# A change to a kernel

A Trainium2 kernel in raw Bass. Each change is traced through the code before it is run; then its result is given, and at the end why.

## The inputs

From the reference program:

~~~python
kernel_name = 'mk_conv_attn_hybrid_d2_conv_nchw128_a9adb0'
~~~

The reference program's inputs, by name, type and shape:

~~~text
x: float32 [2, 128, 48, 48]
L0_conv_Wx: float32 [128, 128]
L0_conv_bx: float32 [128]
L0_conv_Wp: float32 [128, 128]
L0_conv_bp: float32 [128]
L0_conv_f_conv_w: float32 [64, 4]
L0_conv_f_conv_b: float32 [64]
L0_conv_f_Wd: float32 [64, 64]
L0_conv_f_bd: float32 [64]
L0_conv_f_WB: float32 [64, 64]
L0_conv_f_WC: float32 [64, 64]
L0_conv_f_Alog: float32 [64, 64]
L0_conv_f_D: float32 [64]
L0_conv_r_conv_w: float32 [64, 4]
L0_conv_r_conv_b: float32 [64]
L0_conv_r_Wd: float32 [64, 64]
L0_conv_r_bd: float32 [64]
L0_conv_r_WB: float32 [64, 64]
L0_conv_r_WC: float32 [64, 64]
L0_conv_r_Alog: float32 [64, 64]
L0_conv_r_D: float32 [64]
L1_attn_w_qkv: float32 [128, 3072]
L1_attn_w_out: float32 [1024, 128]
L1_attn_b_out: float32 [128]
L1_ffn_router_w: float32 [128, 8]
L1_ffn_router_b: float32 [8]
L1_ffn_expert_w: float32 [8, 128, 128]
L1_ffn_expert_b: float32 [8, 128]
~~~

## The kernel

This version passes the check below. Parts that the changes do not touch are left out, as marked.

~~~python
from contextlib import ExitStack
import concourse.bass as bass
from concourse import mybir
ALU = mybir.AluOpType
ACT = mybir.ActivationFunctionType
AX = mybir.AxisListType
F32 = mybir.dt.float32
F16 = mybir.dt.float16
BF16 = mybir.dt.bfloat16
ds = bass.ds
P = 128
NB = 2
L = 48 * 48
NT = L // P
TT = NB * NT
W = 384
NC = L // W
D2 = P // 2
NS = 64
TAPS = 4
NG = 4
GS = NS // NG
NPAIR = NS // 2
H = 8
E = 8
SCALE = float(P) ** -0.5
BANK = 512
class Mem:
    def __init__(self, nc, ctx):
        self.nc, self.ctx = nc, ctx
    def sb(self, name, shape, dt=F32):
        return self.ctx.enter_context(self.nc.sbuf_tensor(name, shape, dt))
    def ps(self, name, shape, dt=F32):
        return self.ctx.enter_context(self.nc.psum_tensor(name, shape, dt))
    def sem(self, name):
        return self.ctx.enter_context(self.nc.semaphore(name))
def load_phase(nc, m, dram, sbuf):
    loaded = m.sem("loaded")
    n = len(sbuf)
    with nc.Block() as block:
        @block.sync
        def _(sp):
            for name in sbuf:
                sp.dma_start(sbuf[name][:], dram[name]).then_inc(loaded, 16)
            sp.wait_ge(loaded, 16 * n)
def stem_phase(nc, m, s):
    xin, u, xt, delta, dx = s["xin"], s["u"], s["xt"], s["delta"], s["dx"]
    par, ident = s["par"], s["ident"]
    bx, cb, bd, dd = (par[:, k:k + 1] for k in (0, 1, 2, 3))
    taps = [par[:, 4 + k:5 + k] for k in range(TAPS)]
    xg = delta
    stats = m.sb("gn_stats", [P, NB, NC, 6])
    mv = m.sb("gn_mv", [P, NB, 2])
    moments = m.sb("gn_moments", [P, NB, 2])
    group = m.sb("gn_group", [P, NB, 2])
    gvar = m.sb("gn_var", [P, NB])
    rstd = m.sb("gn_rstd", [P, NB])
    eps = m.sb("gn_eps", [P, 1])
    gps = m.ps("gn_ps", [P, BANK])
    proj = m.ps("proj_ps", [P, 4, BANK])
    dve = m.sem("stem_dve")
    stats_in = m.sem("moments_ready")
    group_ps = m.sem("group_ready")
    var_in = m.sem("gvar_ready")
    std_in = m.sem("gstd_ready")
    xg_in = m.sem("xg_ready")
    u_ps = m.sem("u_ps_ready")
    u_in = m.sem("u_ready")
    v_in = m.sem("conv_ready")
# ... lines 70 to 76 left out
    const_in = m.sem("stem_const")
    with nc.Block() as block:
        @block.vector
        def _(v):
            count = 0
            def link(ins):
                nonlocal count
                count += 1
                ins.then_inc(dve, 1)
                v.wait_ge(dve, count)
            nc.vector.memset(eps[:], 1e-5).then_inc(const_in, 1)
            nc.vector.memset(u[:, :, 0:TAPS - 1], 0.0)
            nc.vector.memset(s["state"][:], 0.0)
            for b in range(NB):
                for c in range(NC):
                    last = nc.vector.bn_stats(stats[:, b, c, :], xin[:, b, c * W:(c + 1) * W])
            link(last)
            for b in range(NB):
                last = nc.vector.bn_aggr(mv[:, b, :], stats[:, b, :, :])
            link(last)
            nc.vector.tensor_copy(moments[:, :, 0], mv[:, :, 0])
            link(nc.vector.tensor_tensor(moments[:, :, 1], mv[:, :, 0], mv[:, :, 0], ALU.mult))
            nc.vector.tensor_tensor(moments[:, :, 1], moments[:, :, 1], mv[:, :, 1],
                                    ALU.add).then_inc(stats_in, 1)
            v.wait_ge(group_ps, 1)
            link(nc.vector.tensor_copy(group[:], gps[:, 0:2 * NB].rearrange("p (b k) -> p b k", b=NB)))
            link(nc.vector.tensor_tensor(gvar[:], group[:, :, 0], group[:, :, 0], ALU.mult))
            nc.vector.tensor_tensor(gvar[:], group[:, :, 1], gvar[:], ALU.subtract).then_inc(var_in, 1)
            v.wait_ge(std_in, 1)
            link(nc.vector.reciprocal(rstd[:], gvar[:]))
            for b in range(NB):
                nc.vector.tensor_scalar(xg[:, b, :], xin[:, b, :], group[:, b, 0:1], rstd[:, b:b + 1],
                                        ALU.subtract, ALU.mult).then_inc(xg_in, 1)
            for b in range(NB):
                v.wait_ge(u_in, 2 * NC * (b + 1))
                link(nc.vector.tensor_scalar(xt[:, b, :], u[:, b, 0:L], taps[0], cb, ALU.mult, ALU.add))
                for k in range(1, TAPS):
                    ins = nc.vector.scalar_tensor_tensor(out=xt[:, b, :], in0=u[:, b, k:k + L], scalar=taps[k],
                                                         in1=xt[:, b, :], op0=ALU.mult, op1=ALU.add)
                    if k < TAPS - 1:
                        link(ins)
                ins.then_inc(v_in, 1)
            for b in range(NB):
                v.wait_ge(z_exp, b + 1)
                scr = s["scratch"][:, b, :]
                link(nc.vector.tensor_scalar(scr, dx[:, b, :], 1.0, None, ALU.add))
                nc.vector.scalar_tensor_tensor(out=dx[:, b, :], in0=scr, scalar=1.0, in1=dx[:, b, :],
                                               op0=ALU.subtract, op1=ALU.subtract).then_inc(u1_in, 1)
                v.wait_ge(u1_in, b + 1)
                link(nc.vector.tensor_tensor(delta[:, b, :], delta[:, b, :], dx[:, b, :], ALU.subtract))
                v.wait_ge(ln_in, b + 1)
                link(nc.vector.tensor_tensor(delta[:, b, :], delta[:, b, :], scr, ALU.add))
                link(nc.vector.tensor_tensor(dx[:, b, :], delta[:, b, :], xt[:, b, :], ALU.mult))
        @block.tensor
        def _(pe):
            pe.wait_ge(stats_in, 1)
            nc.tensor.matmul(gps[:, 0:2 * NB], s["gavg"][:], moments[:].rearrange("p b k -> p (b k)"),
                             start=True, stop=True).then_inc(group_ps, 1)
            for b in range(NB):
                pe.wait_ge(xg_in, b + 1)
                for c in range(NC):
                    k = b * NC + c
                    if k >= 4:
                        pe.wait_ge(u_in, 2 * (k - 3))
                    nc.tensor.matmul(proj[:, k % 4, 0:W], s["wxT"][:], xg[:, b, c * W:(c + 1) * W],
                                     start=True, stop=True).then_inc(u_ps, 1)
            for b in range(NB):
                pe.wait_ge(xt_in, b + 1)
                for c in range(NC):
                    k = b * NC + c
                    if k < 4:
                        pe.wait_ge(u_in, 2 * NB * NC)
                    else:
                        pe.wait_ge(z_used, k - 3)
                    nc.tensor.matmul(proj[:, k % 4, 0:W], s["wd"][:], xt[:, b, c * W:(c + 1) * W],
                                     start=True, stop=True).then_inc(z_ps, 1)
        @block.scalar
        def _(act):
            act.wait_ge(const_in, 1)
            act.wait_ge(var_in, 1)
            nc.scalar.activation(gvar[:], gvar[:], ACT.Sqrt, bias=eps[:]).then_inc(std_in, 1)
            for b in range(NB):
                for c in range(NC):
                    k = b * NC + c
                    act.wait_ge(u_ps, k + 1)
                    lo = TAPS - 1 + c * W
                    nc.scalar.activation(u[0:D2, b, lo:lo + W], proj[0:D2, k % 4, 0:W], ACT.Identity,
                                         bias=bx[0:D2]).then_inc(u_in, 1)
                    hi = TAPS - 1 + L - 1 - c * W
                    nc.scalar.activation(u[D2:P, b, hi - W + 1:hi + 1][:, ::-1], proj[D2:P, k % 4, 0:W],
                                         ACT.Identity, bias=bx[D2:P]).then_inc(u_in, 1)
            for b in range(NB):
                act.wait_ge(v_in, b + 1)
                nc.scalar.activation(xt[:, b, :], xt[:, b, :], ACT.Silu).then_inc(xt_in, 1)
            for b in range(NB):
                act.wait_ge(xt_in, b + 1)
                for c in range(NC):
                    k = b * NC + c
                    act.wait_ge(z_ps, k + 1)
                    cols = slice(c * W, (c + 1) * W)
                    nc.scalar.activation(dx[:, b, cols], proj[:, k % 4, 0:W], ACT.Abs,
                                         bias=bd).then_inc(z_abs, 1)
                    nc.scalar.activation(delta[:, b, cols], proj[:, k % 4, 0:W], ACT.Relu,
                                         bias=bd).then_inc(z_used, 1)
                act.wait_ge(z_abs, NC * (b + 1))
                nc.scalar.activation(dx[:, b, :], dx[:, b, :], ACT.Exp, scale=-1.0).then_inc(z_exp, 1)
            for b in range(NB):
                act.wait_ge(u1_in, b + 1)
                nc.scalar.activation(s["scratch"][:, b, :], s["scratch"][:, b, :], ACT.Ln).then_inc(ln_in, 1)
            nc.scalar.activation(s["alog"][:], s["alog"][:], ACT.Exp).then_inc(const_in, 1)
            act.wait_ge(const_in, 2)
            nc.scalar.mul(s["aneg"][:], s["alog"][:], -1.0)
        @block.gpsimd
        def _(pool):
            nc.gpsimd.tensor_scalar(s["dd"][:], ident[:], dd, None, ALU.mult)
            nc.gpsimd.tensor_copy(s["sel"][:], s["sel32"][:])
def split_phase(nc, m, s, b):
    xt, parts = s["xt"], s["parts"]
    ps = m.ps(f"bc_ps{b}", [P, 4, 2, BANK])
    rest = m.sb(f"bc_rest{b}", [P, 4, 2, W])
    ps_ready = m.sem(f"bc_ps_ready{b}")
    first = m.sem(f"first_part{b}")
    rest_in = m.sem(f"rest_ready{b}")
    second = m.sem(f"second_part{b}")
    third = m.sem(f"third_part{b}")
    jobs = [(g, c) for g in range(2 * NG) for c in range(0, NC, 2)]
    def out(g, c, rows):
        return parts[rows, g, c * W:(c + 2) * W].rearrange("p (j w) -> p j w", j=2)
    with nc.Block() as block:
        @block.tensor
        def _(pe):
            for k, (g, c) in enumerate(jobs):
                if k >= 4:
                    pe.wait_ge(rest_in, k - 3)
                for j in range(2):
                    mm = nc.tensor.matmul(ps[:, k % 4, j, 0:W], s["bcw"][:, g, :],
                                          xt[:, b, (c + j) * W:(c + j + 1) * W], start=True, stop=True)
                mm.then_inc(ps_ready, 1)
        @block.scalar
        def _(act):
            for k, (g, c) in enumerate(jobs):
                act.wait_ge(ps_ready, k + 1)
                nc.scalar.copy(out(g, c, slice(0, P)), ps[:, k % 4, :, 0:W]).then_inc(first, 1)
                if k >= 1:
                    g1, c1 = jobs[k - 1]
                    act.wait_ge(rest_in, k)
                    nc.scalar.copy(out(g1, c1, slice(D2, P)), rest[D2:P, (k - 1) % 4]).then_inc(second, 1)
            act.wait_ge(rest_in, len(jobs))
            nc.scalar.copy(out(*jobs[-1], slice(D2, P)), rest[D2:P, (len(jobs) - 1) % 4]).then_inc(second, 1)
        @block.vector
        def _(v):
            for k, (g, c) in enumerate(jobs):
                v.wait_ge(first, k + 1)
                if k >= 4:
                    v.wait_ge(third, k - 3)
                nc.vector.tensor_tensor(rest[D2:P, k % 4], ps[D2:P, k % 4, :, 0:W], out(g, c, slice(D2, P)),
                                        ALU.subtract).then_inc(rest_in, 1)
        @block.gpsimd
        def _(pool):
            rows = slice(96, P)
            for k, (g, c) in enumerate(jobs):
                pool.wait_ge(second, k + 1)
                nc.gpsimd.tensor_tensor(out(g, c, rows), rest[rows, k % 4], out(g, c, rows),
                                        ALU.subtract).then_inc(third, 1)
def scan_phase(nc, m, s, b):
    xt, delta, dx, u = s["xt"], s["delta"], s["dx"], s["u"]
    parts, sel, aneg, state = s["parts"], s["sel"], s["aneg"], s["state"]
    bps = m.ps(f"b_ps{b}", [P, 2, BANK])
    cps = m.ps(f"c_ps{b}", [P, 2, BANK])
    da = m.ps(f"da_ps{b}", [P, 2, BANK])
    yps = m.ps(f"y_ps{b}", [P, BANK])
    dbx = m.sb(f"dbx{b}", [P, 2, 2, W])
    hh = m.sb(f"h{b}", [P, 2, 2, W])
    csb = m.sb(f"c_sb{b}", [P, 2, 2, W])
    prod = m.sb(f"ch{b}", [P, 2, 2, W])
    names = ("b_ready", "c_ready", "c_copied", "da_ready", "dbx_ready", "scanned", "prod_ready",
             "state_saved", "summed", "y_taken")
    (b_ready, c_ready, c_copied, da_ready, dbx_ready, scanned, prod_ready,
     state_saved, summed, y_taken) = (m.sem(f"{n}{b}") for n in names)
    last_pair = NC * NPAIR - 1
    def pairs(engine, step):
        for c in range(NC):
            head = 1 if c else 3
            for q in range(head):
                step(c, q, q % 2, c * NPAIR + q)
            with engine.Fori(head // 2, NPAIR // 2 - 2) as k:
                q = 2 * k + 1
                step(c, q, 1, c * NPAIR + q)
                step(c, q + 1, 0, c * NPAIR + q + 1)
            for q in range(NPAIR - 3, NPAIR):
                step(c, q, q % 2, c * NPAIR + q)
    with nc.Block() as block:
        @block.tensor
        def _(pe):
            def broadcast(c, q, n, base, ps, used, ready):
                if not (isinstance(n, int) and n < 1):
                    pe.wait_ge(used, n)
                if isinstance(q, int):
                    c, q = (c + 1, q - NPAIR) if q >= NPAIR else (c, q)
                    g, i = q // (GS // 2), q % (GS // 2)
                    rhs = parts[:, base + g, c * W:(c + 1) * W]
                    lhs = [sel[:, (2 * i + j) * P:(2 * i + j + 1) * P] for j in range(2)]
                else:
                    g, i = q // (GS // 2), q % (GS // 2)
                    flat = parts[:].rearrange("p g l -> p (g l)")
                    rhs = flat[:, ds(g * L + (base * L + c * W), W)]
                    lhs = [sel[:, ds(i * (2 * P) + j * P, P)] for j in range(2)]
                for j in range(2):
                    mm = nc.tensor.matmul(ps[:, j, 0:W], lhs[j], rhs, start=True, stop=True)
                mm.then_inc(ready, 1)
            def broadcast_b(c, q, n):
                if not (isinstance(n, int) and n > last_pair):
                    broadcast(c, q, n, 0, bps, dbx_ready, b_ready)
            def broadcast_c(c, q, n):
                if not (isinstance(n, int) and n > last_pair):
                    broadcast(c, q, n, NG, cps, c_copied, c_ready)
            def add(par, n, closes=False):
                pe.wait_ge(prod_ready, n + 1)
                for j in range(2):
                    mm = nc.tensor.matmul(yps[:, 0:W], s["ident"][:], prod[:, par, j, :],
                                          start=False, stop=closes and j == 1)
                mm.then_inc(summed, 1)
            def step(c, q, par, n):
                first = isinstance(q, int) and q == 0
                broadcast_c(c, q + 1, n + 1)
                broadcast_b(c, q + 2, n + 2)
                if first:
                    if c >= 1:
                        add(1 - par, n - 1, closes=True)
                        pe.wait_ge(y_taken, 2 * c)
                    nc.tensor.matmul(yps[:, 0:W], s["dd"][:], xt[:, b, c * W:(c + 1) * W],
                                     start=True, stop=False)
                else:
                    add(1 - par, n - 1)
            broadcast_b(0, 0, 0)
            broadcast_c(0, 0, 0)
            broadcast_b(0, 1, 1)
            pairs(pe, step)
            add(1, last_pair, closes=True)
        @block.scalar
        def _(act):
            def take_y(c):
                act.wait_ge(summed, (c + 1) * NPAIR)
                lo, hi = TAPS - 1 + c * W, TAPS - 1 + L - 1 - c * W
                nc.scalar.copy(u[0:D2, b, lo:lo + W], yps[0:D2, 0:W]).then_inc(y_taken, 1)
                nc.scalar.copy(u[D2:P, b, hi - W + 1:hi + 1][:, ::-1], yps[D2:P, 0:W]).then_inc(y_taken, 1)
            def step(c, q, par, n):
                early = isinstance(n, int) and n < 1
                for j in range(2):
                    if not early:
                        act.wait_ge(scanned, 2 * n - 1 + j)
                    nc.scalar.activation(da[:, j, 0:W], delta[:, b, c * W:(c + 1) * W], ACT.Exp,
                                         scale=aneg[:, 2 * q + j:2 * q + j + 1] if isinstance(q, int)
                                         else aneg[:, ds(2 * q + j, 1)]).then_inc(da_ready, 1)
                act.wait_ge(c_ready, n + 1)
                if not (isinstance(n, int) and n < 2):
                    act.wait_ge(prod_ready, n - 1)
                nc.scalar.copy(csb[:, par], cps[:, :, 0:W]).then_inc(c_copied, 1)
                if c >= 1 and isinstance(q, int) and q == 0:
                    take_y(c - 1)
            pairs(act, step)
            take_y(NC - 1)
        @block.vector
        def _(v):
            def times_b(c, par, n):
                v.wait_ge(b_ready, n + 1)
                dxc = dx[:, b, c * W:(c + 1) * W].rearrange("p (o w) -> p o w", o=1).broadcast_to([P, 2, W])
                nc.vector.tensor_tensor(dbx[:, par], bps[:, :, 0:W], dxc, ALU.mult).then_inc(dbx_ready, 1)
            def step(c, q, par, n):
                if not (isinstance(n, int) and n < 2):
                    v.wait_ge(state_saved, n - 1)
                v.wait_ge(dbx_ready, n + 1)
                for j in range(2):
                    v.wait_ge(da_ready, 2 * n + 1 + j)
                    initial = state[:, 2 * q + j:2 * q + j + 1] if isinstance(q, int) else \
                        state[:, ds(2 * q + j, 1)]
                    nc.vector.tensor_tensor_scan(hh[:, par, j, :], da[:, j, 0:W], dbx[:, par, j, :],
                                                 initial if c else 0.0, ALU.mult,
                                                 ALU.add).then_inc(scanned, 1)
                    if j == 0 and not (isinstance(n, int) and n == last_pair):
                        if not (isinstance(n, int) and n < 1):
                            v.wait_ge(scanned, 2 * n)
                        times_b(c + (isinstance(q, int) and q == NPAIR - 1), 1 - par, n + 1)
            times_b(0, 0, 0)
            pairs(v, step)
        @block.gpsimd
        def _(pool):
            def step(c, q, par, n):
                pool.wait_ge(scanned, 2 * n + 2)
                pool.wait_ge(c_copied, n + 1)
                if not (isinstance(n, int) and n < 2):
                    pool.wait_ge(summed, n - 1)
                nc.gpsimd.tensor_tensor(prod[:, par], hh[:, par], csb[:, par], ALU.mult).then_inc(prod_ready, 1)
                keep = state[:, 2 * q:2 * q + 2] if isinstance(q, int) else state[:, ds(2 * q, 2)]
                nc.gpsimd.tensor_copy(keep, hh[:, par, :, W - 1]).then_inc(state_saved, 1)
            pairs(pool, step)
def token_phase(nc, m, s):
    t, u, xin, ident = s["t"], s["u"], s["xin"], s["ident"]
    tok_hi, tok_lo, xT_hi, xT_lo = s["tok_hi"], s["tok_lo"], s["xT_hi"], s["xT_lo"]
    tps = m.ps("t_ps", [P, 2, 4, P])
    xps = m.ps("xh_ps", [P, 2, 4, P])
    stats = m.sb("ln1_stats", [P, TT, 6])
    mv = m.sb("ln1_mv", [P, TT, 2])
    std = m.sb("ln1_std", [P, TT])
    rstd = m.sb("ln1_rstd", [P, TT])
    eps = m.sb("ln1_eps", [P, 1])
    xh = m.sb("xh", [P, TT, P])
    t_ps = m.sem("t_ps_ready")
    t_in = m.sem("t_ready")
    st = m.sem("ln1_stats_ready")
    mv_in = m.sem("ln1_mv_ready")
    std_in = m.sem("ln1_std_ready")
    rstd_in = m.sem("ln1_rstd_ready")
    xh_in = m.sem("xh_ready")
    ones_in = m.sem("xh_ones")
    hi_in = m.sem("tok_hi_ready")
    x_ps = m.sem("xT_ps_ready")
    xhi = m.sem("xT_hi_ready")
    xlo = m.sem("xT_lo_ready")
    NQ = TT // 4
    with nc.Block() as block:
        @block.tensor
        def _(pe):
            for k in range(NQ):
                if k >= 2:
                    pe.wait_ge(t_in, k - 1)
                for r in range(4):
                    b, i = divmod(4 * k + r, NT)
                    lo = TAPS - 1 + i * P
                    nc.tensor.matmul(tps[:, k % 2, r, :], u[:, b, lo:lo + P], s["wpT"][:],
                                     start=True, stop=False)
                    mm = nc.tensor.matmul(tps[:, k % 2, r, :], xin[:, b, i * P:(i + 1) * P], ident[:],
                                          start=False, stop=True)
                mm.then_inc(t_ps, 1)
            pe.wait_ge(ones_in, 1)
            for k in range(NQ):
                if k >= 2:
                    pe.wait_ge(xlo, k - 1)
                for r in range(4):
                    mm = nc.tensor.transpose(xps[:, k % 2, r, :], xh[:, 4 * k + r, :], ident[:])
                mm.then_inc(x_ps, 1)
        @block.vector
        def _(v):
            nc.vector.memset(eps[:], 1e-5)
            for k in range(NQ):
                v.wait_ge(t_ps, k + 1)
                bp = s["rows"][:, 0:P].rearrange("p (o c) -> p o c", o=1).broadcast_to([P, 4, P])
                nc.vector.tensor_tensor(t[:, 4 * k:4 * k + 4, :], tps[:, k % 2], bp, ALU.add).then_inc(t_in, 1)
            v.wait_ge(t_in, NQ)
            for k in range(TT):
                last = nc.vector.bn_stats(stats[:, k, :], t[:, k, :])
            last.then_inc(st, 1)
            v.wait_ge(st, 1)
            for k in range(TT):
                last = nc.vector.bn_aggr(mv[:, k, :], stats[:, k, :])
            last.then_inc(mv_in, 1)
            v.wait_ge(std_in, 1)
            nc.vector.reciprocal(rstd[:], std[:]).then_inc(rstd_in, 1)
            v.wait_ge(rstd_in, 1)
            for k in range(TT):
                last = nc.vector.tensor_scalar(xh[:, k, :], t[:, k, :], mv[:, k, 0:1], rstd[:, k:k + 1],
                                               ALU.subtract, ALU.mult)
            last.then_inc(xh_in, 1)
            v.wait_ge(xh_in, 1)
            nc.vector.memset(xh[:, :, 0], 1.0).then_inc(ones_in, 1)
            bo = s["rows"][:, P:2 * P].rearrange("p (o c) -> p o c", o=1).broadcast_to([P, TT, P])
            nc.vector.tensor_tensor(t[:], t[:], bo, ALU.add)
            for k in range(NQ):
                v.wait_ge(xhi, k + 1)
                cols = slice(4 * k * P, (4 * k + 4) * P)
                nc.vector.tensor_tensor(xT_lo[:, cols], xps[:, k % 2].rearrange("p r t -> p (r t)"),
                                        xT_hi[:, cols], ALU.subtract).then_inc(xlo, 1)
        @block.scalar
        def _(act):
            act.wait_ge(mv_in, 1)
            nc.scalar.activation(std[:], mv[:, :, 1], ACT.Sqrt, bias=eps[:]).then_inc(std_in, 1)
            for k in range(NQ):
                act.wait_ge(x_ps, k + 1)
                nc.scalar.copy(xT_hi[:, 4 * k * P:(4 * k + 4) * P],
                               xps[:, k % 2].rearrange("p r t -> p (r t)")).then_inc(xhi, 1)
        @block.gpsimd
        def _(pool):
            pool.wait_ge(ones_in, 1)
            nc.gpsimd.tensor_copy(tok_hi[:], xh[:]).then_inc(hi_in, 1)
            pool.wait_ge(hi_in, 1)
            nc.gpsimd.tensor_tensor(tok_lo[:], xh[:], tok_hi[:], ALU.subtract)
def weight_phase(nc, m, s):
    wqkvT, wo = s["wqkvT"], s["wo"]
# ... lines 465 to 476 left out
    all_in = m.sem("m_allbig_ready")
    with nc.Block() as block:
        @block.vector
        def _(v):
            count = 0
            def link(ins):
                nonlocal count
                count += 1
                ins.then_inc(step_in, 1)
                v.wait_ge(step_in, count)
            for k in range(3):
                for h in range(H):
                    last = nc.vector.tensor_scalar(dT[:, k, h, :], wqkvT[:, k, h, :], wqkvT[:, k, h, 0:1],
                                                   None, ALU.subtract)
            last.then_inc(d_in, 1)
            nc.vector.memset(vo[:], 0.0)
            v.wait_ge(w_ps, 1)
            qk = wps[:, 0:2].rearrange("p a r e -> p (a r) e")
            nc.vector.tensor_reduce(ext[:, 0, :], qk, AX.X, ALU.max)
            link(nc.vector.tensor_reduce(ext[:, 1, :], qk, AX.X, ALU.min))
            nc.vector.scalar_tensor_tensor(out=big[:], in0=ext[:, 1, :], scalar=-1.0, in1=ext[:, 0, :],
                                           op0=ALU.mult, op1=ALU.max).then_inc(big_in, 1)
            v.wait_ge(all_in, 1)
            link(nc.vector.tensor_scalar(allbig[:], allbig[:], 1e-30, None, ALU.max))
            link(nc.vector.reciprocal(inv[:], allbig[:]))
            nc.vector.tensor_scalar(escale[:], allbig[:], SCALE, None, ALU.mult)
            for h in range(H):
                last = nc.vector.tensor_scalar(mn[:, h, :], wps[:, h // 4, h % 4, :], inv[:, h:h + 1], None,
                                               ALU.mult)
            link(last)
            link(nc.vector.tensor_copy(m_hi[:], mn[:].rearrange("p h e -> p (h e)")))
            nc.vector.tensor_tensor(m_lo[:], mn[:].rearrange("p h e -> p (h e)"), m_hi[:], ALU.subtract)
            v.wait_ge(w_ps, 2)
            nc.vector.tensor_copy(vo[:, :, 0:P], wps[:, 2:4].rearrange("p a r e -> p (a r) e"))
            nc.vector.memset(vo[0:1, :, P:P + 1], 1.0)
            nc.vector.tensor_copy(s["ident16"][:], s["ident"][:])
        @block.tensor
        def _(pe):
            pe.wait_ge(d_in, 1)
            for h in range(H):
                mm = nc.tensor.matmul(wps[:, h // 4, h % 4, :], dT[:, 0, h, :], dT[:, 1, h, :],
                                      start=True, stop=True)
            mm.then_inc(w_ps, 1)
            for h in range(H):
                mm = nc.tensor.matmul(wps[:, 2 + h // 4, h % 4, :], dT[:, 2, h, :], wo[:, h, :],
                                      start=True, stop=True)
            mm.then_inc(w_ps, 1)
        @block.gpsimd
        def _(pool):
            pool.wait_ge(big_in, 1)
            nc.gpsimd.partition_all_reduce(allbig[:], big[:], P, bass.bass_isa.ReduceOp.max).then_inc(all_in, 1)
def attention_phase(nc, m, s):
    t, xT_hi, xT_lo, tok_hi, tok_lo = s["t"], s["xT_hi"], s["xT_lo"], s["tok_hi"], s["tok_lo"]
    m_hi, m_lo, vo, escale, ident16 = s["m_hi"], s["m_lo"], s["vo"], s["escale"], s["ident16"]
    NF = NB * H * NC
    KP = NT // 2
    RING = 3 * NC
    TC = W // P
# ... lines 535 to 549 left out
    OW = P + 1
# ... lines 551 to 573 left out
    def image(F):
        return F // (H * NC)
    def at(F):
        return (F % RING) * W
    def tile(F):
        return image(F) * NT + (F % NC) * TC
    def head(F):
        return (F // NC) % H
    LEAD = 2 * NC
    MLEAD = NC
    def schedule(engine, body):
        def turn(G, half, proj=True, mx=True, row=True, main=True, prev=True):
            body(G, half, proj, mx, row, main, prev)
        for G in range(2):
            turn(G, G, mx=False, row=False, main=False, prev=False)
        with engine.Fori(1, MLEAD // 2) as k:
            G = 2 * k
# ... lines 591 to 594 left out
        with engine.Fori((MLEAD + 2) // 2, LEAD // 2) as k:
            G = 2 * k
# ... lines 597 to 600 left out
        with engine.Fori((LEAD + 2) // 2, NF // 2) as k:
            G = 2 * k
            turn(G, 0)
            turn(G + 1, 1)
        with engine.Fori(NF // 2, (NF + MLEAD) // 2) as k:
            G = 2 * k
# ... lines 607 to 610 left out
        with engine.Fori((NF + MLEAD + 2) // 2, (NF + LEAD) // 2) as k:
            G = 2 * k
            turn(G, 0, proj=False, mx=False, row=False)
            turn(G + 1, 1, proj=False, mx=False, row=False)
    def wait(engine, sem, value):
        if not isinstance(value, int) or value > 0:
            engine.wait_ge(sem, value)
    with nc.Block() as block:
        @block.tensor
        def _(pe):
            def misc_free(G, user, proj, row, prev):
                if user == "out" and row:
                    pe.wait_ge(row_in, G - MLEAD)
                elif user != "proj" and proj:
                    pe.wait_ge(qh_in, G + 1)
                    pe.wait_ge(ql_in, G + 1)
                elif prev:
                    wait(pe, o_in, G - LEAD - 1)
                    if isinstance(G, int) and G == LEAD + 1:
                        pe.wait_ge(row_in, G - MLEAD - 1)
                elif row:
                    pe.wait_ge(row_in, G - MLEAD - 1)
                    pe.wait_ge(ql_in, G)
                elif not (isinstance(G, int) and G == 0):
                    pe.wait_ge(qh_in, G)
                    pe.wait_ge(ql_in, G)
            def project(G):
                cols = ds(image(G) * L + (G % NC) * W, W)
                w = ds(head(G) * P, P)
                nc.tensor.matmul(misc[:, 0:W], m_hi[:, w], xT_hi[:, cols], start=True, stop=False)
                nc.tensor.matmul(misc[:, 0:W], m_hi[:, w], xT_lo[:, cols], start=False, stop=False)
                nc.tensor.matmul(misc[:, 0:W], m_lo[:, w], xT_hi[:, cols], start=False,
                                 stop=True).then_inc(q_ps, 1)
            def weighted_sum(kp, F, n):
                if kp == 0:
# ... lines 646 to 648 left out
                for j in range(2):
# ... lines 650 to 653 left out
                    mm = nc.tensor.matmul(pvps[:, 0:W], tok_lo[:, keys], hi, start=False,
                                          stop=kp == KP - 1 and j == 1)
                mm.then_inc(pv_done, 1)
            def output(F, par):
                pe.wait_ge(z_in, F + 1)
                w = ds(head(F) * OW, OW)
                for i in range(TC):
                    mm = nc.tensor.matmul(out_ps[:, i, :], z[:, par, i * P:(i + 1) * P], vo_flat[:, w],
                                          start=True, stop=True)
                mm.then_inc(o_ps, 1)
            def body(G, half, proj, mx, row, main, prev):
                F, M, R = G - LEAD, G - MLEAD, G - MLEAD - 1
                for kp in range(KP):
                    n, nm = F * KP + kp, M * KP + kp
                    if kp == 0 and proj:
                        misc_free(G, "proj", proj, row, prev)
                        project(G)
                    if kp == 3 and row:
                        misc_free(G, "row", proj, row, prev)
                        pe.wait_ge(mneg_in, R + 1)
                        for i in range(TC):
                            mm = nc.tensor.matmul(misc[0:1, i * P:(i + 1) * P], mneg[:, 1 - half, i:i + 1],
                                                  ident16[:], start=True, stop=True)
                        mm.then_inc(row_ps, 1)
                    if kp == 5 and prev:
                        misc_free(G, "out", proj, row, prev)
                        output(F - 1, 1 - half)
                    if main:
# ... lines 682 to 687 left out
                        for j in range(2):
                            keys = ds(k0 + (2 * kp + j) * P, P)
                            o = sps[:, sb, j, 0:W]
                            nc.tensor.matmul(o, xT_hi[:, keys], q_hi[:, q], start=True, stop=False)
                            nc.tensor.matmul(o, xT_hi[:, keys], q_lo[:, q], start=False, stop=False)
                            mm = nc.tensor.matmul(o, xT_lo[:, keys], q_hi[:, q], start=False, stop=True)
                        mm.then_inc(s_ready, 1)
                    if mx:
# ... lines 696 to 699 left out
                        for j in range(2):
                            keys = ds(image(M) * L + (2 * (kp % 3) + j) * W, W)
                            mm = nc.tensor.matmul(mps[:, j, 0:W], q_hi[:, q], xT_hi[:, keys],
                                                  start=True, stop=True)
                        mm.then_inc(mx_ps, 1)
                    if kp >= 2 and main:
                        weighted_sum(kp - 2, F, n - 2)
                    elif kp < 2 and prev:
                        weighted_sum(kp + KP - 2, F - 1, n - 2)
            schedule(pe, body)
# ... lines 710 to 714 left out
        def _(act):
            def take_z(F, par):
                act.wait_ge(pv_done, (F + 1) * KP)
                wait(act, o_ps, F)
                nc.scalar.copy(z[:, par, :], pvps[:, 0:W]).then_inc(z_in, 1)
            def body(G, half, proj, mx, row, main, prev):
                F, R = G - LEAD, G - MLEAD - 1
                if main:
                    nc.scalar.copy(scale[:, half:half + 1], escale[:, ds(head(F), 1)]).then_inc(scale_in, 1)
                    act.wait_ge(scale_in, F + 1)
                for kp in range(KP):
                    if kp == 0 and proj:
                        act.wait_ge(q_ps, G + 1)
                        nc.scalar.copy(q_hi[:, ds(at(G), W)], misc[:, 0:W]).then_inc(qh_in, 1)
                    if kp == 2 and prev:
                        take_z(F - 1, 1 - half)
                    if kp == 3 and row:
                        act.wait_ge(row_ps, R + 1)
                        nc.scalar.copy(q_hi[0:1, ds(at(R), W)], misc[0:1, 0:W]).then_inc(row_in, 1)
                    if main:
                        n = F * KP + kp
                        src = sps[:, (half + kp) % 2, :, 0:W]
                        sc = scale[:, half:half + 1]
                        act.wait_ge(s_ready, n + 1)
                        wait(act, pv_done, n - 2)
                        nc.scalar.activation(p_hi[:, kp % 3], src, ACT.Exp, scale=sc).then_inc(exp_hi, 1)
                        wait(act, lo_in, n - 2)
                        nc.scalar.activation(p32[:, kp % 3], src, ACT.Exp, scale=sc).then_inc(exp_in, 1)
            schedule(act, body)
            take_z(NF - 1, 1)
        @block.vector
        def _(v):
            def add_output(F, par):
                v.wait_ge(o_ps, F + 1)
                nc.vector.reciprocal(rl[:, par, :], out_ps[:, :, P]).then_inc(rl_in, 1)
                v.wait_ge(rl_in, F + 1)
                for i in range(TC):
                    tok = t_flat[:, ds((tile(F) + i) * P, P)]
                    ins = nc.vector.scalar_tensor_tensor(out=tok, in0=out_ps[:, i, 0:P],
                                                         scalar=rl[:, par, i:i + 1], in1=tok,
                                                         op0=ALU.mult, op1=ALU.add)
                ins.then_inc(o_in, 1)
            def body(G, half, proj, mx, row, main, prev):
                F, M, R = G - LEAD, G - MLEAD, G - MLEAD - 1
                if row:
                    v.wait_ge(mx_part, (R + 1) * KP)
                    nc.vector.tensor_reduce(mx_sb[:, 1 - half, :], mxp[:, 1 - half], AX.X,
                                            ALU.max).then_inc(mx_in, 1)
                    v.wait_ge(mx_in, R + 1)
                    nc.vector.tensor_scalar(mneg[:, 1 - half, :], mx_sb[:, 1 - half, :], -1.0, None,
                                            ALU.mult).then_inc(mneg_in, 1)
                for kp in range(KP):
                    n, nm = F * KP + kp, M * KP + kp
                    if mx:
                        v.wait_ge(mx_ps, nm + 1)
                        nc.vector.tensor_reduce(mxp[:, half, kp // 3, kp % 3:kp % 3 + 1], mps[:, :, 0:W],
                                                AX.XY, ALU.max).then_inc(mx_part, 1)
                    if kp == 0 and proj:
                        v.wait_ge(qh_in, G + 1)
                        cols = ds(at(G), W)
                        nc.vector.tensor_tensor(q_lo[:, cols], misc[:, 0:W], q_hi[:, cols],
                                                ALU.subtract).then_inc(ql_in, 1)
                    if kp == 5 and prev:
                        add_output(F - 1, 1 - half)
                    if main:
                        v.wait_ge(exp_in, n + 1)
                        wait(v, pv_done, n - 2)
                        nc.vector.tensor_tensor(p_lo[:, kp % 3], p32[:, kp % 3], p_hi[:, kp % 3],
                                                ALU.subtract).then_inc(lo_in, 1)
            schedule(v, body)
            add_output(NF - 1, 1)
def expert_phase(nc, m, s, out):
# ... lines 787 to 795 left out
    before = m.sb("before", [P, E, E])
# ... lines 797 to 821 left out
    NQ = TT // 4
    with nc.Block() as block:
        @block.vector
        def _(v):
            count = 0
            def link(ins):
                nonlocal count
                count += 1
                ins.then_inc(dve, 1)
                v.wait_ge(dve, count)
            nc.vector.memset(eps[:], 1e-5)
            link(nc.vector.memset(before[:], 0.0))
            for e in range(1, E):
                nc.vector.memset(before[:, e, 0:e], 1.0)
            for k in range(TT):
                last = nc.vector.bn_stats(stats[:, k, :], t[:, k, :])
            link(last)
            for k in range(TT):
                last = nc.vector.bn_aggr(mv[:, k, :], stats[:, k, :])
            last.then_inc(mv_in, 1)
            v.wait_ge(std_in, 1)
            link(nc.vector.reciprocal(rstd[:], std[:]))
            for k in range(TT):
                ins = nc.vector.tensor_scalar(x2[:, k, :], t[:, k, :], mv[:, k, 0:1], rstd[:, k:k + 1],
                                              ALU.subtract, ALU.mult)
                if k % 4 == 3:
                    ins.then_inc(x2_in, 1)
            v.wait_ge(r_ps, 1)
            rb = s["rows"][:, 2 * P:2 * P + E].rearrange("p (o c) -> p o c", o=1).broadcast_to([P, TT, E])
            link(nc.vector.tensor_tensor(lg[:], rps[:, 0:TT * E].rearrange("p (t e) -> p t e", t=TT), rb,
                                         ALU.add))
            link(nc.vector.tensor_reduce(top[:], lg[:], AX.X, ALU.max))
            full = [P, TT, E, E]
            topb = top[:].rearrange("p (t o) -> p t o", o=1).broadcast_to([P, TT, E])
            nc.vector.tensor_tensor(ex[:], lg[:], topb, ALU.subtract).then_inc(sub_in, 1)
            mine = lg[:].rearrange("p t (e o) -> p t e o", o=1).broadcast_to(full)
            other = lg[:].rearrange("p t (o j) -> p t o j", o=1).broadcast_to(full)
            pre = before[:].rearrange("p (o e) j -> p o e j", o=1).broadcast_to(full)
            nc.vector.tensor_tensor(gt[:], other, mine, ALU.is_gt)
            link(nc.vector.tensor_tensor(eq[:], other, mine, ALU.is_equal))
            link(nc.vector.tensor_tensor(eq[:], eq[:], pre, ALU.mult))
            link(nc.vector.tensor_tensor(gt[:], gt[:], eq[:], ALU.add))
            link(nc.vector.tensor_reduce(rank[:], gt[:], AX.X, ALU.add))
            v.wait_ge(ex_in, 1)
            link(nc.vector.scalar_tensor_tensor(out=ex[:], in0=rank[:], scalar=2.0, in1=ex[:],
                                                op0=ALU.is_lt, op1=ALU.mult))
            link(nc.vector.tensor_reduce(den[:], ex[:], AX.X, ALU.add))
            link(nc.vector.reciprocal(den[:], den[:]))
            denb = den[:].rearrange("p (t o) -> p t o", o=1).broadcast_to([P, TT, E])
            nc.vector.tensor_tensor(wgt[:], ex[:], denb, ALU.mult).then_inc(w_in, 1)
            v.wait_ge(w_in, 1)
            for k in range(0, TT, 2):
                for e in range(E):
                    if e % 4 == 0:
                        v.wait_ge(e_ps, k + 1 + e // 4)
                    for r in range(2):
                        if e:
                            v.wait_ge(e_used, k * E + 2 * e + r - 1)
                        nc.vector.scalar_tensor_tensor(
                            out=t[:, k + r, :], in0=eps_ps[:, r, e // 4, (e % 4) * P:(e % 4 + 1) * P],
                            scalar=wgt[:, k + r, e:e + 1], in1=t[:, k + r, :], op0=ALU.mult,
                            op1=ALU.add).then_inc(e_used, 1)
        @block.tensor
        def _(pe):
            for k in range(NQ):
                pe.wait_ge(x2_in, k + 1)
                if k >= 2:
                    pe.wait_ge(a_used, k - 1)
                for r in range(4):
                    mm = nc.tensor.transpose(aps[:, k % 2, r * P:(r + 1) * P], x2[:, 4 * k + r, :], ident[:])
                mm.then_inc(a_ps, 1)
            pe.wait_ge(a_used, NQ)
            for k in range(TT):
                mm = nc.tensor.matmul(rps[:, k * E:(k + 1) * E], x2T[:, k, :], s["rw"][:], start=True,
                                      stop=True)
            mm.then_inc(r_ps, 1)
            def experts(k):
                for j in range(2):
                    if k >= 2:
                        pe.wait_ge(e_used, (k - 2) * E + (j + 1) * E)
                    for r in range(2):
                        mm = nc.tensor.matmul(eps_ps[:, r, j, :], x2T[:, k + r, :],
                                              s["ew"][:, 4 * j:4 * j + 4, :].rearrange("p e c -> p (e c)"),
                                              start=True, stop=True)
                    mm.then_inc(e_ps, 1)
            def result(k):
                pe.wait_ge(a_used, NQ + NQ + k - 1 if k >= 1 else 2 * NQ)
                pe.wait_ge(e_used, (4 * k + 4) * E)
                for r in range(4):
                    i = 4 * k + r
                    o = aps[:, k % 2, r * P:(r + 1) * P]
                    nc.tensor.matmul(o, t[:, i, :], ident[:], start=True, stop=False)
                    mm = nc.tensor.matmul(o, s["eb"][:], wT[:, i * P:(i + 1) * P], start=False, stop=True)
                mm.then_inc(a_ps, 1)
            experts(0)
            pe.wait_ge(w_in, 1)
            for k in range(NQ):
                pe.wait_ge(a_used, NQ + k - 1)
                for r in range(4):
                    mm = nc.tensor.transpose(aps[0:E, k % 2, r * P:(r + 1) * P], wgt[:, 4 * k + r, :],
                                             ident[:])
                mm.then_inc(a_ps, 1)
            for k in range(2, TT, 2):
                experts(k)
                if k % 4 == 0:
                    result(k // 4 - 1)
            result(NQ - 1)
        @block.scalar
        def _(act):
            act.wait_ge(mv_in, 1)
            nc.scalar.activation(std[:], mv[:, :, 1], ACT.Sqrt, bias=eps[:]).then_inc(std_in, 1)
            for k in range(NQ):
                act.wait_ge(a_ps, k + 1)
                nc.scalar.copy(x2T[:, 4 * k:4 * k + 4, :].rearrange("p r t -> p (r t)"),
                               aps[:, k % 2, :]).then_inc(a_used, 1)
            act.wait_ge(sub_in, 1)
            nc.scalar.activation(ex[:], ex[:], ACT.Exp).then_inc(ex_in, 1)
            for k in range(NQ):
                act.wait_ge(a_ps, NQ + k + 1)
                nc.scalar.copy(wT[:, 4 * k * P:(4 * k + 4) * P], aps[0:E, k % 2, :]).then_inc(a_used, 1)
            for k in range(NQ):
                act.wait_ge(a_ps, 2 * NQ + k + 1)
                if k >= 2:
                    act.wait_ge(stored[k % 2], 16 * SPL[k - 2])
                nc.scalar.copy(ob[:, k % 2, :], aps[:, k % 2, :]).then_inc(a_used, 1)
        @block.sync
        def _(sp):
            for k in range(NQ):
                sp.wait_ge(a_used, 2 * NQ + k + 1)
                for b, lo, hi in SPANS[k]:
                    off = lo - 4 * k * P
                    sp.dma_start(out[b, :, lo - b * L:hi - b * L],
                                 ob[:, k % 2, off:off + hi - lo]).then_inc(stored[k % 2], 16)
            for k in (NQ - 2, NQ - 1):
                sp.wait_ge(stored[k % 2], 16 * SPL[k])
def spans(k):
    lo, hi = 4 * k * P, (4 * k + 4) * P
    return [(b, max(lo, b * L), min(hi, (b + 1) * L)) for b in range(NB)
            if max(lo, b * L) < min(hi, (b + 1) * L)]
SPANS = [spans(k) for k in range(TT // 4)]
SPL = [sum(len(x) for x in SPANS[k % 2:k + 1:2]) for k in range(TT // 4)]
def hybrid_kernel(nc, dram, out):
    with ExitStack() as ctx:
        m = Mem(nc, ctx)
        s = {"ident": m.sb("ident", [P, P]), "t": None}
# ... lines 967 to 970 left out
        s["wpT"] = m.sb("wpT", [P, P])
        with ExitStack() as outer:
            mo = Mem(nc, outer)
            s["xin"] = mo.sb("xin", [P, NB, L])
            s["u"] = mo.sb("u", [P, NB, L + TAPS - 1])
            with ExitStack() as inner:
                mi = Mem(nc, inner)
                for name, shape in (("par", [P, 8]), ("alog", [P, NS]), ("aneg", [P, NS]), ("wxT", [P, P]),
# ... lines 979 to 982 left out
                for name in ("xt", "delta", "dx"):
                    s[name] = mi.sb(name, [P, NB, L])
                with ExitStack() as part:
                    mp = Mem(nc, part)
                    s["scratch"] = mp.sb("scratch", [P, NB, L])
                    s["sel32"] = mp.sb("sel32", [P, GS * P])
                    first = ("xin", "gavg", "wxT", "par", "ident", "wd", "alog", "sel32", "bcw", "wpT", "rows",
                             "rw", "ew", "eb")
                    load_phase(nc, mp, dram, {k: s[k] for k in first})
                    stem_phase(nc, mp, s)
                with ExitStack() as part:
                    s["parts"] = Mem(nc, part).sb("parts", [P, 2 * NG, L], BF16)
                    for b in range(NB):
                        with ExitStack() as one:
                            split_phase(nc, Mem(nc, one), s, b)
                        with ExitStack() as one:
                            scan_phase(nc, Mem(nc, one), s, b)
            raise_t = Mem(nc, outer)
            token_out(nc, raise_t, s, dram, out)
def token_out(nc, mo, s, dram, out):
# ... lines 1003 to 1005 left out
    for name in ("xT_hi", "xT_lo"):
        s[name] = mo.sb(name, [P, TT * P], F16)
    with ExitStack() as part:
        token_phase(nc, Mem(nc, part), s)
    with ExitStack() as heads:
# ... lines 1011 to 1031 left out
    par = np.zeros((P, 8), f32)
# ... lines 1033 to 1064 left out
def kernel(**inputs):
    import numpy as np
    from concourse import bacc
    from concourse.bass_utils import run_bass_kernel_spmd
    nc = bacc.Bacc("TRN2", target_bir_lowering=False, num_devices=1)
    arrays = {f"in_{k}": np.ascontiguousarray(v) for k, v in _layout(inputs).items()}
    dram = {k[3:]: nc.dram_tensor(k, a.shape, mybir.dt.from_np(a.dtype), kind="ExternalInput").ap()
            for k, a in arrays.items()}
    out = nc.dram_tensor("out", (NB, P, L), F32, kind="ExternalOutput").ap()
    hybrid_kernel(nc, dram, out)
    r = run_bass_kernel_spmd(nc, [arrays], core_ids=[0])
    return r.results[0]["out"].reshape(NB, P, 48, 48)
~~~

## The check

Each version is built for the chip and then run in the instruction-level simulator with its race detector on. The run must end, and the outputs must be finite and agree with the reference within bounds. A version can fail by a data race, a semaphore race, a deadlock, NaN or inf, wrong values, a read of memory that it has not written, or a refusal by the build. The simulator fills memory that was never written with NaN and refuses most reads of bytes that still belong to an earlier tile. The race detector takes semaphore waits and drains, with what follows from them, as order. Queue order serves between TensorE's matmuls and transposes, except in the row-tile case below; on another engine it does not order a compute instruction's write after an earlier compute instruction's read, whatever the distance. It also counts as data races, when nothing orders them, two engines on one PSUM bank and 32-partition quadrant, reads included; two matmuls from different row tiles of one tiling mode into one bank and quadrant; and two Pool instructions in which different Q7 cores both read or both write the same 16 partitions, the cores being counted from each operand's start partition. A wait on an engine's compute instruction covers its earlier compute instructions. Most reads of SBUF or PSUM bytes last written under another tensor's name are refused, padding included.

## Change 1, to the kernel above

~~~diff
--- before.py
+++ after.py
@@ -21,6 +21,7 @@
 NG = 4
 GS = NS // NG
 NPAIR = NS // 2
+NH = 4
 H = 8
 E = 8
 SCALE = float(P) ** -0.5
@@ -246,7 +247,7 @@
     da = m.ps(f"da_ps{b}", [P, 2, BANK])
     yps = m.ps(f"y_ps{b}", [P, BANK])
     dbx = m.sb(f"dbx{b}", [P, 2, 2, W])
-    hh = m.sb(f"h{b}", [P, 2, 2, W])
+    hh = m.sb(f"h{b}", [P, NH, 2, W])
     csb = m.sb(f"c_sb{b}", [P, 2, 2, W])
     prod = m.sb(f"ch{b}", [P, 2, 2, W])
     names = ("b_ready", "c_ready", "c_copied", "da_ready", "dbx_ready", "scanned", "prod_ready",
@@ -256,15 +257,14 @@
     last_pair = NC * NPAIR - 1
     def pairs(engine, step):
         for c in range(NC):
-            head = 1 if c else 3
+            head = 1 if c else 1 + NH
             for q in range(head):
-                step(c, q, q % 2, c * NPAIR + q)
-            with engine.Fori(head // 2, NPAIR // 2 - 2) as k:
-                q = 2 * k + 1
-                step(c, q, 1, c * NPAIR + q)
-                step(c, q + 1, 0, c * NPAIR + q + 1)
-            for q in range(NPAIR - 3, NPAIR):
-                step(c, q, q % 2, c * NPAIR + q)
+                step(c, q, q % NH, c * NPAIR + q)
+            with engine.Fori(head // NH, NPAIR // NH - 1) as k:
+                for i in range(1, NH + 1):
+                    step(c, NH * k + i, i % NH, c * NPAIR + NH * k + i)
+            for q in range(NPAIR - NH + 1, NPAIR):
+                step(c, q, q % NH, c * NPAIR + q)
     with nc.Block() as block:
         @block.tensor
         def _(pe):
@@ -296,10 +296,11 @@
                     mm = nc.tensor.matmul(yps[:, 0:W], s["ident"][:], prod[:, par, j, :],
                                           start=False, stop=closes and j == 1)
                 mm.then_inc(summed, 1)
-            def step(c, q, par, n):
+            def step(c, q, buf, n):
                 first = isinstance(q, int) and q == 0
-                broadcast_c(c, q + 1, n + 1)
+                par = buf % 2
                 broadcast_b(c, q + 2, n + 2)
+                broadcast_c(c, q + 2, n + 2)
                 if first:
                     if c >= 1:
                         add(1 - par, n - 1, closes=True)
@@ -311,6 +312,7 @@
             broadcast_b(0, 0, 0)
             broadcast_c(0, 0, 0)
             broadcast_b(0, 1, 1)
+            broadcast_c(0, 1, 1)
             pairs(pe, step)
             add(1, last_pair, closes=True)
         @block.scalar
@@ -320,7 +322,7 @@
                 lo, hi = TAPS - 1 + c * W, TAPS - 1 + L - 1 - c * W
                 nc.scalar.copy(u[0:D2, b, lo:lo + W], yps[0:D2, 0:W]).then_inc(y_taken, 1)
                 nc.scalar.copy(u[D2:P, b, hi - W + 1:hi + 1][:, ::-1], yps[D2:P, 0:W]).then_inc(y_taken, 1)
-            def step(c, q, par, n):
+            def step(c, q, buf, n):
                 early = isinstance(n, int) and n < 1
                 for j in range(2):
                     if not early:
@@ -328,10 +330,11 @@
                     nc.scalar.activation(da[:, j, 0:W], delta[:, b, c * W:(c + 1) * W], ACT.Exp,
                                          scale=aneg[:, 2 * q + j:2 * q + j + 1] if isinstance(q, int)
                                          else aneg[:, ds(2 * q + j, 1)]).then_inc(da_ready, 1)
-                act.wait_ge(c_ready, n + 1)
-                if not (isinstance(n, int) and n < 2):
-                    act.wait_ge(prod_ready, n - 1)
-                nc.scalar.copy(csb[:, par], cps[:, :, 0:W]).then_inc(c_copied, 1)
+                    if j == 0:
+                        act.wait_ge(c_ready, n + 1)
+                        if not (isinstance(n, int) and n < 2):
+                            act.wait_ge(prod_ready, n - 1)
+                        nc.scalar.copy(csb[:, buf % 2], cps[:, :, 0:W]).then_inc(c_copied, 1)
                 if c >= 1 and isinstance(q, int) and q == 0:
                     take_y(c - 1)
             pairs(act, step)
@@ -342,15 +345,16 @@
                 v.wait_ge(b_ready, n + 1)
                 dxc = dx[:, b, c * W:(c + 1) * W].rearrange("p (o w) -> p o w", o=1).broadcast_to([P, 2, W])
                 nc.vector.tensor_tensor(dbx[:, par], bps[:, :, 0:W], dxc, ALU.mult).then_inc(dbx_ready, 1)
-            def step(c, q, par, n):
-                if not (isinstance(n, int) and n < 2):
-                    v.wait_ge(state_saved, n - 1)
+            def step(c, q, buf, n):
+                par = buf % 2
+                if not (isinstance(n, int) and n < NH):
+                    v.wait_ge(state_saved, n - NH + 1)
                 v.wait_ge(dbx_ready, n + 1)
                 for j in range(2):
                     v.wait_ge(da_ready, 2 * n + 1 + j)
                     initial = state[:, 2 * q + j:2 * q + j + 1] if isinstance(q, int) else \
                         state[:, ds(2 * q + j, 1)]
-                    nc.vector.tensor_tensor_scan(hh[:, par, j, :], da[:, j, 0:W], dbx[:, par, j, :],
+                    nc.vector.tensor_tensor_scan(hh[:, buf, j, :], da[:, j, 0:W], dbx[:, par, j, :],
                                                  initial if c else 0.0, ALU.mult,
                                                  ALU.add).then_inc(scanned, 1)
                     if j == 0 and not (isinstance(n, int) and n == last_pair):
@@ -361,14 +365,15 @@
             pairs(v, step)
         @block.gpsimd
         def _(pool):
-            def step(c, q, par, n):
+            def step(c, q, buf, n):
+                par = buf % 2
                 pool.wait_ge(scanned, 2 * n + 2)
                 pool.wait_ge(c_copied, n + 1)
                 if not (isinstance(n, int) and n < 2):
                     pool.wait_ge(summed, n - 1)
-                nc.gpsimd.tensor_tensor(prod[:, par], hh[:, par], csb[:, par], ALU.mult).then_inc(prod_ready, 1)
+                nc.gpsimd.tensor_tensor(prod[:, par], hh[:, buf], csb[:, par], ALU.mult).then_inc(prod_ready, 1)
                 keep = state[:, 2 * q:2 * q + 2] if isinstance(q, int) else state[:, ds(2 * q, 2)]
-                nc.gpsimd.tensor_copy(keep, hh[:, par, :, W - 1]).then_inc(state_saved, 1)
+                nc.gpsimd.tensor_copy(keep, hh[:, buf, :, W - 1]).then_inc(state_saved, 1)
             pairs(pool, step)
 def token_phase(nc, m, s):
     t, u, xin, ident = s["t"], s["u"], s["xin"], s["ident"]
~~~

### Trace

1. The hunks in diff order:
- `NH = 4` is a new constant.
- `hh` grows from [P, 2, 2, W] to [P, NH, 2, W].
- `pairs` unrolls by NH, with head 1 or 5 and tail `range(29, 32)`. It passes `q % NH`.
- PE `step` takes `buf` and sets `par = buf % 2`. `broadcast_b(n + 2)` now comes first, followed by `broadcast_c` at q + 2, n + 2 (it was q + 1, n + 1). This touches cps, c_copied and c_ready.
- The PE prologue gains `broadcast_c(0, 1, 1)`.
- The ACT `step` moves the cps to csb copy between the two `da` activations. `take_y` stays at the end.
- The DVE `step` waits `state_saved, n - NH + 1` and writes `hh[:, buf, j, :]`.
- The Pool `step` reads `hh[:, buf]` and keeps `par` for prod and csb.

2. Does `pairs` visit each pair once? NC = 2304/384 = 6, NPAIR = 32.
- c = 0: q 0..4, then `Fori(1, 7)` gives 4k+1..4k+4 = 5..28, then 29..31.
- c ≥ 1: q 0, then `Fori(0, 7)` gives 1..28, then 29..31.

The slot is `i % NH`, equal to q % 4, and since 32 is a multiple of 4 it also equals n % 4. Coverage and slots agree on every engine.

3. Do the PE operands stay in range? A register q reaches 28, so q + 2 ≤ 30 and g = q // 8 ≤ 3. Integers q = 30, 31 give 32, 33, which `(c + 1, q - NPAIR)` wraps. At c = 5, n + 2 = 192 and 193 exceed last_pair = 191 and are skipped. With the prologue issuing C(0) and C(1), c_ready counts one per pair in order.

4. Is hh reused safely? scan(n) writes slot n % 4, last held by pair n-4. `v.wait_ge(state_saved, n - NH + 1)` means that the saves of pairs 0..n-4 are complete. The Pool product of n-4 precedes that save on Pool and is covered by the wait. At n = 4 the wait is 1, at n = 5 it is 2. The wait closes the reuse. Each read by Pool follows `pool.wait_ge(scanned, 2 * n + 2)`, so both halves of the slot are written first.

5. Is `state` still ordered? At c = 1, q = 0, n = 32, the scan reads the state of pair 0. The wait is state_saved ≥ 29, so pair 0's save has landed. Pool overwrites that state only after scanned ≥ 66, past the reading scans. This is ordered.

6. Are csb and cps safe?
- Copy(n) into csb slot n % 2 waits `prod_ready, n - 1`, which is the product of n-2, the slot's previous reader.
- C(n+2) overwrites cps after c_copied ≥ n+2, so copy(n+1) has ended, and the copy itself waits c_ready.

The Trainium skill's PSUM page asks for semaphores by bank and quadrant between engines; these two waits give that for both cps banks. The da banks keep `scanned, 2 * n - 1 + j`: da(n, 0) follows scan(n-1, 0), and da(n, 1) follows scan(n-1, 1).

7. Does an ordinary step make progress now that PE waits for a later copy? Take n = 10.
- B(12) waits dbx_ready ≥ 12, which is times_b(11) in DVE step 10, after scan(10, 0). That needs b_ready ≥ 12, issued in PE step 9, so it arrives.
- C(12) waits c_copied ≥ 12, which is copy(11) in ACT step 11. It needs scanned ≥ 21 (scan(10, 0)), c_ready ≥ 12 (issued in PE step 9) and prod_ready ≥ 10 (product of pair 9).
- Product 9 needs scanned ≥ 20, c_copied ≥ 10 and summed ≥ 8. Adds 0..8 have been issued by the end of PE step 9, so summed reaches 9.

Nothing here needs add(9), which PE issues later in step 10. Middle steps proceed.

8. Start-up: PE step 0 waits dbx_ready ≥ 2 and c_copied ≥ 2. Copy(0) waits c_ready ≥ 1. Copy(1) waits scanned ≥ 1 and c_ready ≥ 2, which the new prologue call provides; the product wait is skipped for n < 2. Scan(0, 0) needs only da(0, 0) and dbx(0). The first step passes, and `dd` matmul opens yps.

9. What of the chunk boundary, where `take_y` sits in ACT's stream? Take c = 1, q = 0, n = 32. PE's order in this step is `broadcast_b(1, 2, 34)`, `broadcast_c(1, 2, 34)`, then `add(1 - par, 31, closes=True)`.
- Adds issued before step 32 are those of pairs 0..30, because step 0 issued none. So summed can reach 31 at most.
- B(34) waits dbx_ready ≥ 34: times_b(33) in DVE step 32, after scan(32, 0), which needs da(32, 0). ACT issues that early in its step 32. b_ready ≥ 34 came from PE step 31. B passes.
- C(34) waits c_copied ≥ 34, so copies of pairs 0..33 must be complete.

ACT in step 32 issues da(32, 0), copy(32), making c_copied 33, then da(32, 1). Then `if c >= 1 and isinstance(q, int) and q == 0: take_y(c - 1)` runs `act.wait_ge(summed, (c + 1) * NPAIR)` with argument 0: summed ≥ 32. Copy(33) lies in ACT step 33, behind this wait.

10. Can anything else supply either count? c_copied is incremented only by the ACT copy; summed only by `add` on PE. PE stands at c_copied ≥ 34 with add(31) behind it. ACT stands at summed ≥ 32 with copy(33) behind it. Each waits for an instruction after the other's wait in program order. The old lookahead of n + 1 asked for 33, which copy(32) before `take_y` supplied; the new one asks for one more. The cycle follows from fixed instruction order and is independent of timing.

11. The other engines then run dry. Pool can form product 31 and product 32 (summed ≥ 31 holds), and then has no scan of 33 to use. DVE scans pair 32, forms dbx(33), then needs da_ready ≥ 67, which ACT never reaches. None of them releases PE or ACT.

12. Space: hh adds 6144 bytes per partition. Unprinted allocations keep an exact total from being formed; the large printed ones in this phase (xin, u, xt, delta, dx, parts and the four scan buffers) come to about 160,000 bytes, well under the 208 KiB usable. PSUM stays 7 banks. The new operands are the same kinds as before: Pool reads SBUF only, and the scan writes SBUF.

13. Weighing: indexing, hh slots, state, csb, cps and da are ordered by waits, and no race appears in chunk 0 ahead of the boundary. The only fault found is the cycle at n = 32 in the first scan phase, between `pe.wait_ge(used, 34)` on c_copied and `act.wait_ge(summed, 32)`. It is certain on every schedule, so a deadlock is forecast.

Verdict before the run: it deadlocks (chance of passing: 2 in 100).

### Result

The version deadlocked.

~~~text
DeadlockException: Deadlock detected!
simulate(): machine quiescent with 23 timeline(s) still parked — deadlock:
  Core 0: PE waits for ACT, ACT waits for PE.
  The program has branches, so an instruction said to be still to come may never run.
  Core 0: PE is stuck at I-881 (Matmult, kernel.py:285): c_copied0 (Sem125) is 33 and must be >= 34. ACT I-2179 (TensorCopy, kernel.py:337) would add 1, but comes 9 instructions after I-2148, where ACT is stuck; 38 more instructions would add to it.
  Core 0: ACT is stuck at I-2148 (TensorCopy, kernel.py:323): summed0 (Sem131) is 31 and must be >= 32. PE I-885 (Matmult, kernel.py:296) would add 1, but comes 3 instructions after I
~~~

## Trying a fix

Steps 9 and 10 found this cycle. The message matches: PE stands at `c_copied0` 33 of 34, ACT at `summed0` 31 of 32. A repair has to issue the closing add ahead of the C wait; moving `broadcast_c` last in PE's `step` keeps its lookahead.

~~~diff
--- before.py
+++ after.py
@@ -301,5 +301,4 @@
                 par = buf % 2
                 broadcast_b(c, q + 2, n + 2)
-                broadcast_c(c, q + 2, n + 2)
                 if first:
                     if c >= 1:
@@ -310,4 +309,5 @@
                 else:
                     add(1 - par, n - 1)
+                broadcast_c(c, q + 2, n + 2)
             broadcast_b(0, 0, 0)
             broadcast_c(0, 0, 0)
~~~

At n = 32, add(31) needs product 31, whose inputs are issued earlier. It brings summed to 32, `take_y` runs, and copy(33) can bring c_copied to 34. In ordinary steps add(n-1) needs only C(n-1), issued in step n-3. The cps wait and all operands stay the same. The new risk is a fault after the first boundary, which the deadlock hid; the traced waits on hh, state and csb make that unlikely. Chance of passing: 92 in 100.

The patched version passed the check.

The pass confirms that the cycle is gone and that no other fault was hidden behind it in this check; the patched version was not run on a chip. The patch cures the fault and keeps the whole change. C(n+2) now queues behind the add, but its own wait already implied that product. The forecast's "needs only C(n-1)" is too narrow: product n-1 also waits on `scanned`. Moving only the closing add up, ahead of the C wait, would serve too. The try's "has to" is too strict: by the count in step 10, going back to the lookahead of n + 1 also ends the cycle, but it gives up part of the change.

## Why change 1 failed

The deciding rule comes from the code and the message: a wait blocks what follows it on its engine, so two waits that each need an instruction queued behind the other never end. Before the change, PE's wait was met by a copy that ACT issued ahead of `take_y`. The hang guide of the Trainium skill names an unsatisfiable set of semaphore waits as a usual cause, so the same waits would hang a chip (not run).

The trace in hindsight. Step 9 decided it, and the message prints its four values. Step 10's claim that neither count has another source holds in the code. Recounted, these hold too: the three ranges of `pairs` in step 2, the product's wait of summed ≥ 8 in step 7, da_ready ≥ 67 in step 11, and the 6144 added bytes in step 12. The result also settles that no earlier fault stopped the simulator before pair 32. The patched version's pass supports the closures on hh slots, state and csb under this checker. Step 12 rests partly on left-out allocations and says so.

To carry over. When a producer's lookahead in a semaphore pipeline grows, recount its wait wherever the consumer also waits for something that the producer issues behind that wait; here that is the chunk boundary. A steady middle step, such as pair 10 here, does not show the cycle.
